# A change to a kernel

A Trainium2 kernel in raw Bass. Each change is traced through the code before it is run; then its result is given, and at the end why.

## The inputs

From the reference program:

~~~python
kernel_name = 'mk_macaron_d1_jaxref_r8_54efab'
_drawn_inputs = setup_inputs
def setup_inputs(seed: int=0):
    np.random.seed(seed)
    _w = jnp.asarray
    def _L0_attn_setup():
        import jax, jax.numpy as jnp
        import numpy as np
        B, S, D, H = (2, 256, 128, 16)
        HD = D // H
        def _rope_cos_sin(seq_len, head_dim, base=10000.0):
            i = jnp.arange(head_dim // 2, dtype=jnp.float32)
            theta = base ** (-2.0 * i / head_dim)
            m = jnp.arange(seq_len, dtype=jnp.float32)
            ang = jnp.outer(m, theta)
            return (jnp.cos(ang), jnp.sin(ang))
        def _apply_rope(x, cos, sin):
            xr = x[..., 0::2]
            xi = x[..., 1::2]
            c = cos[None, :, None, :]
            s = sin[None, :, None, :]
            out_r = xr * c - xi * s
            out_i = xr * s + xi * c
            return jnp.stack([out_r, out_i], axis=-1).reshape(x.shape)
        key = jax.random.key(seed)
        ks = jax.random.split(key, 7)
        sc = 1.0 / np.sqrt(D)
        return {'x': jax.random.normal(ks[0], (B, S, D), dtype=jnp.float32), 'wq_w': jax.random.normal(ks[1], (D, D), dtype=jnp.float32) * sc, 'wq_b': jax.random.normal(ks[2], (D,), dtype=jnp.float32) * 0.01, 'wk_w': jax.random.normal(ks[3], (D, D), dtype=jnp.float32) * sc, 'wk_b': jax.random.normal(ks[4], (D,), dtype=jnp.float32) * 0.01, 'wv_w': jax.random.normal(ks[5], (D, D), dtype=jnp.float32) * sc, 'wv_b': jax.random.normal(ks[6], (D,), dtype=jnp.float32) * 0.01}
    _L0_attn_in = _L0_attn_setup()
    def _L0_ffn_setup():
        import jax, jax.numpy as jnp
        import numpy as np
        key = jax.random.key(seed)
        k1, k2, k3, k4 = jax.random.split(key, 4)
        B, T, M = (4, 256, 128)
        E, F = (16, 512)
        x = jax.random.normal(k1, (B, T, M), dtype=jnp.float32) * 0.02
        Wg = jax.random.normal(k2, (M, E), dtype=jnp.float32) * 0.02
        w1 = jax.random.normal(k3, (E, M, F), dtype=jnp.float32) * 0.02
        w2 = jax.random.normal(k4, (E, F, M), dtype=jnp.float32) * 0.02
        return {'x': x, 'Wg': Wg, 'w1': w1, 'w2': w2}
    _L0_ffn_in = _L0_ffn_setup()
    _d = {'L0_attn_x': _L0_attn_in['x'], 'L0_attn_wq_w': _L0_attn_in['wq_w'], 'L0_attn_wq_b': _L0_attn_in['wq_b'], 'L0_attn_wk_w': _L0_attn_in['wk_w'], 'L0_attn_wk_b': _L0_attn_in['wk_b'], 'L0_attn_wv_w': _L0_attn_in['wv_w'], 'L0_attn_wv_b': _L0_attn_in['wv_b'], 'L0_ffn_Wg': _L0_ffn_in['Wg'], 'L0_ffn_w1': _L0_ffn_in['w1'], 'L0_ffn_w2': _L0_ffn_in['w2']}
    _x0 = _d['L0_attn_x']
    _d['L0_attn_x'] = jax.random.normal(jax.random.fold_in(jax.random.key(seed), 1), (8, 512, 128), dtype=_x0.dtype)
    del _x0
    return _d
def setup_inputs(seed=0):
    import zlib
    import numpy as np
    out = dict(_drawn_inputs(seed))
    spreads = {}
    factors = {'L0_attn_wq_b': 8.0,
     'L0_attn_wk_b': 8.0,
     'L0_attn_wv_b': 5.327,
     'L0_ffn_Wg': 8.0,
     'L0_ffn_w1': 8.0,
     'L0_ffn_w2': 8.0}
    for name, (base, spread) in spreads.items():
        noise = np.random.default_rng([zlib.crc32(name.encode()), seed]).standard_normal(out[name].shape)
        drawn = base * np.exp(spread * noise) if base else spread * noise
        out[name] = jnp.asarray(drawn.astype(out[name].dtype))
    for name, factor in factors.items():
        out[name] = (out[name] * factor).astype(out[name].dtype)
    return out
~~~

## The kernel

This version passes the check below. Parts that the changes do not touch are left out, as marked.

~~~python
from contextlib import ExitStack
import concourse.bass as bass
from concourse import mybir
ALU = mybir.AluOpType
ACT = mybir.ActivationFunctionType
AX = mybir.AxisListType
F32 = mybir.dt.float32
BF16 = mybir.dt.bfloat16
I32 = mybir.dt.int32
U32 = mybir.dt.uint32
P = 128
BATCH, SEQ, D = 8, 512, 128
TOKENS = BATCH * SEQ
TT = SEQ // P
EXPERTS, HID = 16, 512
# ... lines 16 to 19 left out
EPS = 1e-5
NOWHERE = 1 << 20
UNROLL = 4
class Steps:
    def __init__(self, eng, sem, start=0):
        self.eng, self.sem, self.start, self.n = eng, sem, start, 0
    def did(self, instruction):
        instruction.then_inc(self.sem, 1)
        self.n += 1
    def settle(self):
        self.eng.wait_ge(self.sem, self.start + self.n)
ROUTE_STEPS = 15
STAGES = 2
TILES = TOKENS // P
GROUP = 8
GROUPS = TILES // GROUP
TABLE = 2
# ... lines 37 to 47 stand in the diff
ALL_QUADS = BATCH * QUADS
PREPARED = 6
def macaron_block_kernel(nc, x, wq_t, wk_t, wv_t, qk_bias, v_bias, wg, w1, w2, rope, identity, count_mats,
                         expert_iota, token_number, out):
    SCALE = 1.0 / float(HEAD_DIM) ** 0.5
    with ExitStack() as ctx:
        def sb(name, shape, dt):
            return ctx.enter_context(nc.sbuf_tensor(name, shape, dt))
        def sem(name):
            return ctx.enter_context(nc.semaphore(name))
        y_rows = nc.dram_tensor("y_rows", (TOKENS + 1, D), F32).ap()
        slots = nc.dram_tensor("slots", (TOKENS, ROW), F32).ap()
        ident = sb("ident", [P, P], F32)
# ... lines 61 to 74 left out
        minus_half = sb("minus_half", [P, TT], F32)
# ... lines 76 to 80 left out
        first = sb("first", [P, TT], F32)
# ... lines 82 to 105 left out
        weight_of = sb("weight_of", [P, TILES], F32)
# ... lines 107 to 110 left out
        y_row_of = sb("y_row_of", [P, TILES], I32)
# ... lines 112 to 126 left out
        psum = ctx.enter_context(nc.psum_tensor("psum", [P, 8, 512], F32))
        consts_loaded = sem("consts_loaded")
        weights_loaded = sem("weights_loaded")
        w2_loaded = [sem(f"w2_loaded{c}") for c in range(EXPERTS // UNROLL)]
        x_loaded = [sem(f"x_loaded{g}") for g in range(GROUPS)]
        empty_ready = sem("empty_ready")
        slots_cleared = sem("slots_cleared")
        no_row_written = sem("no_row_written")
# ... lines 135 to 154 left out
        weights_ready = sem("weights_ready")
# ... lines 156 to 164 left out
        y_row_ready = sem("y_row_ready")
        slots_gathered = [sem(f"slots_gathered{k}") for k in range(UNROLL)]
        y_written = [sem(f"y_written{k}") for k in range(UNROLL)]
# ... lines 168 to 197 left out
        bias_sb = sb("bias_sb", [P, 4], F32)
        v_bias_sb = sb("v_bias_sb", [P, D], F32)
        rope_sb = sb("rope_sb", [P, 2, SEQ], F32)
        x1_rows = sb("x1_rows", [P, 4, TT, D], F32)
        prep_y = sb("prep_y", [P, 2, TT, D], F32)
        prep_stats = sb("prep_stats", [P, TT, 6], F32)
        prep_moments = sb("prep_moments", [P, TT, 2], F32)
        prep_spread = sb("prep_spread", [P, TT], F32)
        prep_rstd = sb("prep_rstd", [P, TT], F32)
        prep_xn = sb("prep_xn", [P, TT, D], F32)
        prep_xn_t = sb("prep_xn_t", [P, SEQ], F32)
        proj = sb("proj", [P, 4, SEQ], F32)
        turned = sb("turned", [P, 2, SEQ], F32)
        parts = sb("parts", [P, 2, 3, SEQ], BF16)
        v_flat = sb("v_flat", [P, 3, TT, D], F32)
        v_ring = sb("v_ring", [P, QUADS, TT, 4, 32], F32)
        q_ring = sb("q_ring", [P, QUADS, 2, SEQ], BF16)
        k_ring = sb("k_ring", [P, QUADS, 2, SEQ], BF16)
        ident_bf = sb("ident_bf", [P, P], BF16)
        neg_max = sb("neg_max", [P, 2, 2, UNITS], F32)
        shift_rest = sb("shift_rest", [P, 2, UNITS], F32)
        shift_parts = sb("shift_parts", [P, 2, 2, SHIFTS, UNITS], BF16)
        shift_t = sb("shift_t", [2 * SHIFTS * UNITS, P], BF16)
        probs = sb("probs", [P, TT, 4, SEQ], F32)
        out_t = sb("out_t", [P, SEQ], F32)
# ... lines 223 to 225 left out
        x_t = [probs[:, 2, 2 * s:2 * s + 2, :].rearrange("p a c -> p (a c)") for s in range(2)]
        marks = [probs[:, 3, 2 * s:2 * s + 2, :].rearrange("p a c -> p (a c)").bitcast(BF16)
                 .rearrange("p (t c) -> p t c", c=CAP) for s in range(2)]
# ... lines 229 to 234 stand in the diff
        prep_moments_ready = sem("prep_moments_ready")
        prep_rstd_ready = sem("prep_rstd_ready")
        prep_xn_ready = sem("prep_xn_ready")
        v_filled = sem("v_filled")
        ring_cleared = sem("ring_cleared")
        rope_step = sem("rope_step")
        roped = sem("roped")
        first_part_ready = sem("first_part_ready")
        rest_ready = sem("rest_ready")
        second_part_ready = sem("second_part_ready")
        parts_ready = sem("parts_ready")
        parts_written = [sem(f"parts_written{c}") for c in range(2)]
        quad_loaded = [sem(f"quad_loaded{g}") for g in range(QUADS)]
        shift_loaded = sem("shift_loaded")
# ... lines 249 to 253 left out
        shift_kept = sem("shift_kept")
        scores_placed = sem("scores_placed")
        scores_used = sem("scores_used")
        prep_placed = sem("prep_placed")
        prep_kept = sem("prep_kept")
# ... lines 259 to 288 left out
        def invert_group(pool, g):
            pool.wait_ge(all_moments_ready, g + 1)
            nc.gpsimd.tensor_tensor(all_rstd[:, group_tiles(g)], all_spread[:, group_tiles(g)], all_minus_half[:, :],
                                    ALU.pow).then_inc(all_rstd_ready, 1)
# ... lines 293 to 314 left out
        def choose_group(dve, steps, g):
# ... lines 316 to 321 left out
            nc.vector.tensor_tensor(below_of, logits, group_top[:, :].unsqueeze(2).broadcast_to([P, GROUP, EXPERTS]),
                                    ALU.subtract).then_inc(all_below_ready, 1)
# ... lines 324 to 336 left out
        def count_group(pe, g):
            bank, first = 4 + g % 2, GROUP * EXPERTS
            last = 2 * first
# ... lines 340 to 351 left out
        def place_group(dve, steps, g):
            bank, first = 4 + g % 2, GROUP * EXPERTS
# ... lines 354 to 359 left out
            nc.vector.tensor_tensor(carry[:, :], total, carry[:, :], ALU.add).then_inc(carried, 1)
# ... lines 361 to 386 left out
        def weigh_group(dve, g):
            dve.wait_ge(all_exp_ready, g + 1)
            nc.vector.tensor_reduce(group_sum[:, :], group_exp[:, :, :], AX.X, ALU.add).then_inc(sums_read, 1)
# ... lines 390 to 392 left out
            nc.vector.tensor_scalar(weight_of[:, group_tiles(g)], group_sum[:, :], 0.5, None, ALU.mult
                                    ).then_inc(weights_ready, 1)
# ... lines 395 to 404 left out
        def find_y_rows(pool, g):
# ... lines 406 to 410 left out
            nc.gpsimd.tensor_scalar(group_over[:, :], all_loc[:, tiles], float(CAP), float(2 * NO_ROW),
                                    ALU.is_ge, ALU.mult).then_inc(row_step, 1)
            pool.wait_ge(row_step, 4 * g + 2)
            nc.gpsimd.tensor_tensor(group_base[:, :], group_base[:, :], all_loc[:, tiles], ALU.add).then_inc(row_step, 1)
            pool.wait_ge(row_step, 4 * g + 3)
            nc.gpsimd.tensor_tensor(group_base[:, :], group_base[:, :], group_over[:, :], ALU.add).then_inc(row_step, 1)
            pool.wait_ge(row_step, 4 * g + 4)
            nc.gpsimd.tensor_scalar(y_row_of[:, tiles], group_base[:, :], float(NO_ROW), None, ALU.min
                                    ).then_inc(y_row_ready, 1)
# ... lines 420 to 430 left out
        def read_table(dve):
            table = psum[:, 6, 0:ST * TABLE * EXPERTS].rearrange("p (s i e) -> p s i e", s=ST, i=TABLE)
            dve.wait_ge(table_placed, GROUPS)
            nc.vector.tensor_copy(token_tile[:, :, :], table[:, :, 1, :]).then_inc(table_step, 1)
            dve.wait_ge(table_step, 1)
            nc.vector.scalar_tensor_tensor(token_of[:, :, :], token_tile[:, :, :], float(P), table[:, :, 0, :],
                                           ALU.mult, ALU.add).then_inc(table_ready, 1)
# ... lines 438 to 641 left out
        def keep_slots_turned(act, n, k):
            act.wait_ge(slot_xn_t_placed, n + 1)
            nc.scalar.copy(slot_xn_t[:, k % 2, :], psum[:, k % 2, 0:CAP]).then_inc(slot_xn_t_ready, 1)
# ... lines 645 to 650 left out
        def scatter_rows(pool, n):
            k = n % UNROLL
            pool.wait_ge(y_used, n + 1)
            for s in range(ST):
                pool.indirect_dma_start(
# ... lines 656 to 658 left out
                    oob_is_err=False).then_inc(rows_written[k], 16)
        def write_y(sp, n):
            k = n % UNROLL
            sp.wait_ge(y_used, n + 1)
            sp.dma_start(y_rows[n * CAP:(n + 1) * CAP, :].rearrange("(s p) c -> p s c", p=P), new_rows[:, k, :, 0:D]
                         ).then_inc(y_written[k], 16)
# ... lines 665 to 681 left out
        def pool_experts(pool):
            first, last = EXPERTS, 2 * EXPERTS
# ... lines 684 to 689 left out
        def pe_experts(pe, layer):
            first, last = layer * EXPERTS, (layer + 1) * EXPERTS
# ... lines 692 to 698 left out
        def act_experts(act, layer):
            first, last = layer * EXPERTS, (layer + 1) * EXPERTS
# ... lines 701 to 703 left out
            for n in range(first, last):
# ... lines 705 to 710 left out
                if n == 6:
                    act.wait_ge(empty_ready, 4)
                    act.dma_start(y_rows[TOKENS:TOKENS + 1, :], empty[0:1, 0:D]).then_inc(no_row_written, 16)
                    clear_slots(act)
        def dve_experts(dve, layer):
            first, last = layer * EXPERTS, (layer + 1) * EXPERTS
# ... lines 717 to 741 left out
        RING_ORDER = ring_order()
        RING_AT = {item: at for at, item in enumerate(RING_ORDER)}
        def ring_bank(item):
            return 2 + 2 * (RING_AT[item] % 3)
        def wait_ring(pe, item):
            if RING_AT[item] >= 3:
                kind, q, j = RING_ORDER[RING_AT[item] - 3]
                pe.wait_ge(scores_used if kind == "scores" else max_used, q * UNITS + j + 1)
# ... lines 750 to 762 left out
        def bench_order():
# ... lines 764 to 774 left out
            order += [((kind, n), 0) for kind, n in (("sums", ALL_QUADS - 1), ("tokens", BATCH - 1),
                                                     ("logits", BATCH - 1), ("counts", BATCH - 1))]
            return order
        def bench_done(what):
            kind, n = what[:2]
            if kind == "weighed":
                return o_kept, n + 1
            if kind == "shift":
                return shift_kept, n + 1
            if kind == "sums":
                return attended_ready, n + 1
            if kind == "tokens":
                return xn_t_ready, n + 1
            if kind == "logits":
# ... lines 789 to 795 stand in the diff
        def wait_bench(pe, what):
            at = BENCH_ORDER.index((what, BENCH[what])) if (what, BENCH[what]) in BENCH_ORDER else 0
            for earlier, bank in reversed(BENCH_ORDER[:at]):
                if bank == BENCH[what]:
                    pe.wait_ge(*bench_done(earlier))
                    return
        def load_x1(sp, n):
            if n >= 4:
# ... lines 804 to 825 stand in the diff
        def add_first_y(dve, n):
            wait_y(dve, n)
            for t in range(TT):
                i = nc.vector.scalar_tensor_tensor(x1_rows[:, n % 4, t, :], prep_y[:, n % 2, t, :],
# ... lines 830 to 835 stand in the diff
                                    weight_of[:, n * TT:(n + 1) * TT].unsqueeze(2).broadcast_to([P, TT, D]), ALU.mult
                                    ).then_inc(y_weighed, 1)
            pool.wait_ge(y_weighed, n - 1)
            nc.gpsimd.tensor_tensor(x1_rows[:, n % 4, :, :], x1_rows[:, n % 4, :, :], prep_y[:, n % 2, :, :], ALU.add
# ... lines 840 to 871 stand in the diff
            i.then_inc(prep_placed, 1)
        def prep_keep_turned(act, n):
# ... lines 874 to 880 stand in the diff
                             ).then_inc(prep_placed, 1)
        def keep_projection(act, n, c):
            act.wait_ge(prep_placed, n * PREPARED + 2 + c)
            if n > 0:
                act.wait_ge(roped, (n - 1) * 2 + 1 + c // 2)
# ... lines 886 to 892 stand in the diff
                                     wv_sb[:, :], start=True, stop=True)
            i.then_inc(prep_placed, 1)
        def keep_v(act, n):
            act.wait_ge(prep_placed, (n + 1) * PREPARED)
            if n >= 3:
                act.wait_ge(v_filled, (n - 2) * QUADS)
# ... lines 899 to 955 stand in the diff
                v_ring[:, g, :, :, 0:HEAD_DIM],
                v_flat[:, n % 3, :, 32 * g:32 * g + 32].rearrange("p t (h d) -> p t h d", h=4),
                v_bias_sb[:, 32 * g:32 * g + 32].rearrange("p (h d) -> p h d", h=4).unsqueeze(1)
                .broadcast_to([P, TT, 4, HEAD_DIM]), ALU.add).then_inc(v_filled, 1)
        def max_pair(pe, q, j):
            n, g = divmod(q, QUADS)
            pair, tile = divmod(j, TT)
            if j == 0:
                pe.wait_ge(quad_loaded[g], (n + 1) * 64)
            wait_ring(pe, ("max", q, j))
            for par in range(2):
                rows = slice(64 * par, 64 * par + ROWS)
                i = nc.tensor.matmul(psum[:, ring_bank(("max", q, j)) + par, :],
                                     q_ring[rows, g, pair, tile * P:(tile + 1) * P], k_ring[rows, g, pair, :],
                                     start=True, stop=True)
            i.then_inc(max_placed, 1)
        def take_max(dve, q, j):
# ... lines 973 to 975 left out
            dve.wait_ge(max_placed, q * UNITS + j + 1)
            nc.vector.tensor_reduce(neg_max[:, q % 2, :, j], psum[:, bank:bank + 2, :], AX.X, ALU.max,
                                    negate=True).then_inc(max_used, 1)
        def split_shift(pool, q):
            largest, parts_of = neg_max[:, q % 2, :, :], shift_parts[:, q % 2, :, :, :]
            pool.wait_ge(max_used, (q + 1) * UNITS)
# ... lines 982 to 990 left out
            nc.gpsimd.tensor_tensor(parts_of[:, :, 2, :], shift_rest[:, :, :], parts_of[:, :, 1, :], ALU.subtract
                                    ).then_inc(shift_ready, 1)
        def turn_shift(pe, q):
            pe.wait_ge(shift_ready, q + 1)
            wait_bench(pe, ("shift", q))
            nc.tensor.matmul(psum[0:2 * SHIFTS * UNITS, BENCH["shift", q], 0:P],
                             shift_parts[:, q % 2, :, :, :].rearrange("p a i j -> p (a i j)"), ident_bf[:, :],
                             start=True, stop=True).then_inc(shift_placed, 1)
        def keep_shift(act, q):
            act.wait_ge(shift_placed, q + 1)
# ... lines 1001 to 1012 stand in the diff
            if j == 0:
                pe.wait_ge(shift_loaded, (q + 1) * 32)
            wait_ring(pe, ("scores", q, j))
            for par in range(2):
                rows = slice(64 * par, 64 * par + ROWS + SHIFTS)
                i = nc.tensor.matmul(psum[:, ring_bank(("scores", q, j)) + par, :],
                                     k_ring[rows, g, pair, tile * P:(tile + 1) * P], q_ring[rows, g, pair, :],
                                     start=True, stop=True)
            i.then_inc(scores_placed, 1)
        def exponential(act, q, j):
            tile, pair = divmod(j, 2)
            bank = ring_bank(("scores", q, j))
            act.wait_ge(scores_placed, q * UNITS + j + 1)
            nc.scalar.activation(probs[:, tile, 2 * pair:2 * pair + 2, :], psum[:, bank:bank + 2, :], ACT.Exp, scale=SCALE
                                 ).then_inc(scores_used, 1)
        def weigh(pe, q, tile, half):
# ... lines 1029 to 1031 left out
            if half == 0:
                pe.wait_ge(scores_used, q * UNITS + 2 * tile + 2)
            columns = slice(half * (SEQ // 2), (half + 1) * (SEQ // 2))
# ... lines 1035 to 1040 left out
        def keep_sums(act, q):
            act.wait_ge(o_placed, q + 1)
            nc.scalar.copy(out_t[:, :], psum[:, BENCH["weighed", q], :]).then_inc(o_kept, 1)
# ... lines 1044 to 1050 left out
        def divide(dve, q):
# ... lines 1052 to 1056 left out
            if g == 0 and q > 0:
                dve.wait_ge(x2_ready, q // QUADS)
            nc.vector.tensor_tensor(
                attended[:, :, 32 * g:32 * g + 32].rearrange("p t (h d) -> p t h d", h=4), sums[:, :, :, 0:HEAD_DIM],
                weight[:, :, :].unsqueeze(3).broadcast_to([P, TT, 4, HEAD_DIM]), ALU.mult).then_inc(attended_ready, 1)
        def add_residual(eng, unit, b):
            s = b % 2
            eng.wait_ge(attended_ready, (b + 1) * QUADS)
            if b >= 2:
                eng.wait_ge(dispatched[s], 16 * TT * (b // 2))
            if b > 0:
                eng.wait_ge(x2_passed, b * 16)
# ... lines 1069 to 1074 left out
        def pe_batch(pe, b):
            uses = batch_bench(b)
            for g in range(QUADS):
                q = b * QUADS + g
                for j in range(UNITS):
# ... lines 1080 to 1082 left out
                    if (g, j) in uses:
                        kind, n = uses[g, j][:2]
# ... lines 1085 to 1107 left out
        def act_batch(act, b):
            uses = batch_bench(b)
            for g in range(QUADS):
                q = b * QUADS + g
                for j in range(UNITS):
# ... lines 1113 to 1115 left out
                    if (g, j) in uses:
                        kind, n = uses[g, j][:2]
# ... lines 1118 to 1202 left out
        attention_constants = [(wq_sb[:, :, :], wq_t), (wk_sb[:, :, :], wk_t), (wv_sb[:, :], wv_t),
                               (bias_sb[:, :], qk_bias), (v_bias_sb[:, :], v_bias.broadcast_to([P, D])),
                               (rope_sb[:, :, :], rope)]
        def load_x(sp, g):
            for half in range(2):
                first = (2 * g + half) * SEQ
                tiles = slice(g * GROUP + half * TT, g * GROUP + (half + 1) * TT)
# ... lines 1210 to 1220 left out
        def _(sp):
            for g in range(GROUPS):
# ... lines 1223 to 1225 left out
            for n in range(EXPERTS):
                load_w1(sp, n + UNROLL)
                write_y(sp, n)
                if n == 2:
                    for dst, src in attention_constants:
                        sp.dma_start(dst, src).then_inc(weights_loaded, 16)
# ... lines 1232 to 1244 stand in the diff
                sp.wait_ge(dispatched[s], 16 * TT * (BATCH // STAGES))
            for n in range(EXPERTS, EXPERTS + UNROLL):
                load_slots(sp, n)
# ... lines 1248 to 1253 left out
        def _(pool):
            nc.gpsimd.memset(all_minus_half[:, :], -0.5).then_inc(empty_ready, 1)
            nc.gpsimd.memset(minus_half[:, :], -0.5).then_inc(empty_ready, 1)
# ... lines 1257 to 1268 left out
            for g in range(GROUPS):
                fill_table_rhs(pool, g)
            pool.wait_ge(table_ready, 1)
# ... lines 1272 to 1289 stand in the diff
            scatter_tokens(pool, LAST_ROUTED, LAST_ROUTED % 2)
            pool.wait_ge(x2_passed, 16 * BATCH)
            pool_experts(pool)
        @block.vector
        def _(dve):
# ... lines 1295 to 1299 left out
            steps = Steps(dve, group_step)
            measure_group(dve, 0)
            centre_gate(dve)
            for g in range(0, GROUPS, 2):
# ... lines 1304 to 1308 left out
            nc.vector.memset(carry[:, :], 0.0).then_inc(route_step, 1)
            nc.vector.tensor_copy(ident_bf[:, :], ident[:, :])
            nc.vector.memset(k_ring[:, :, :, :], 1.0).then_inc(ring_cleared, 1)
# ... lines 1312 to 1324 stand in the diff
            attend_all(dve, dve_batch)
            divide(dve, LAST_QUAD)
            add_residual(dve, nc.vector, BATCH - 1)
            dve.wait_ge(x2_ready, BATCH)
            s = (BATCH - 1) % 2
            steps = Steps(dve, route_step, route_start(LAST_ROUTED))
            measure(dve, steps, s)
            choose(dve, steps, LAST_ROUTED, BENCH["logits", BATCH - 1])
            route(dve, steps, LAST_ROUTED, s, BENCH["counts", BATCH - 1], BATCH - 1)
            dve_experts(dve, 1)
        @block.scalar
        def _(act):
            for dst, src in routing_constants:
                act.dma_start(dst, src).then_inc(consts_loaded, 16)
            for g in range(GROUPS):
                keep_group(act, g)
# ... lines 1341 to 1352 stand in the diff
            gate_exponentials(act, LAST_ROUTED)
            act_experts(act, 1)
        @block.tensor
        def _(pe):
# ... lines 1357 to 1371 left out
            add_to_table(pe, 1)
            count_group(pe, 3)
            add_to_table(pe, 2)
# ... lines 1375 to 1390 stand in the diff
            for half in range(2):
                weigh(pe, LAST_QUAD, TT - 1, half)
            turn_sums(pe, LAST_QUAD)
            s = (BATCH - 1) % 2
            wait_bench(pe, ("tokens", BATCH - 1))
            turn_tokens(pe, LAST_ROUTED, s, BENCH["tokens", BATCH - 1])
            gate_logits(pe, LAST_ROUTED, s, BENCH["logits", BATCH - 1])
            wait_bench(pe, ("counts", BATCH - 1))
            count_places(pe, LAST_ROUTED, BENCH["counts", BATCH - 1])
            pe_experts(pe, 1)
def kernel(L0_attn_x, L0_attn_wq_w, L0_attn_wq_b, L0_attn_wk_w, L0_attn_wk_b, L0_attn_wv_w, L0_attn_wv_b,
# ... lines 1402 to 1406 left out
    quad, par, feat, pair = np.meshgrid(np.arange(QUADS), np.arange(2), np.arange(HEAD_DIM), np.arange(2),
# ... lines 1408 to 1443 left out
~~~

## The check

Each version is built for the chip and then run in the instruction-level simulator with its race detector on. The run must end, and the outputs must be finite and agree with the reference within bounds. A version can fail by a data race, a semaphore race, a deadlock, NaN or inf, wrong values, a read of memory that it has not written, or a refusal by the build. The simulator fills memory that was never written with NaN and refuses most reads of bytes that still belong to an earlier tile.

## Change 1, to the kernel above

~~~diff
--- before.py
+++ after.py
@@ -37,11 +37,13 @@
 NO_ROW = TOKENS
 HEADS, HEAD_DIM = 16, 8
 QUADS = HEADS // 4
-Q_PARTS = (0, 0, 0, 1, 1, 2)
-K_PARTS = (0, 1, 2, 0, 1, 0)
+Q_PARTS = (0, 0, 0, 1, 2, 1)
+K_PARTS = (1, 2, 0, 0, 0, 1)
 SLOTS = len(Q_PARTS)
-PART_SLOTS = (((0, 2, 1, 0), (3, 4, 1, 1), (5, 5, 1, 2)),
-              ((0, 3, 3, 0), (5, 5, 1, 0), (1, 4, 3, 1), (2, 2, 1, 2)))
+PARTS = 3
+HALF_BANKS = (0, 2)
+PART_SLOTS = (((0, 2, 1), (3, 5, 2), (4, 4, 1)),
+              ((2, 4, 1), (0, 5, 5), (1, 1, 1)))
 ROWS = SLOTS * HEAD_DIM
 SHIFTS = 3
 UNITS = 8
@@ -229,6 +231,13 @@
         qk_rows = nc.dram_tensor("qk_rows", (BATCH, 2, SLOTS, P, SEQ), BF16).ap()
         x1_loaded = [sem(f"x1_loaded{s}") for s in range(4)]
         y_gathered = [sem(f"y_gathered{s}") for s in range(2)]
+        half_gathered = [sem(f"half_gathered{h}") for h in range(2)]
+        half_step = sem("half_step")
+        half_moments_ready = sem("half_moments_ready")
+        half_rstd_ready = sem("half_rstd_ready")
+        sides_rotated = sem("sides_rotated")
+        half_xn_ready = sem("half_xn_ready")
+        half_placed = sem("half_placed")
         x1_ready = sem("x1_ready")
         y_weighed = sem("y_weighed")
         prep_stats_ready = sem("prep_stats_ready")
@@ -789,7 +798,7 @@
                 return below_ready, n + 1
             if kind == "counts":
                 return route_step, route_start(n) + 9
-            return prep_kept, n * PREPARED + {"turn": 1, "project": 2 + what[-1], "v": PREPARED}[kind]
+            return prep_kept, kept_before(n) + {"turn": 1, "project": 2 + what[-1], "v": PREPARED}[kind]
         BENCH_ORDER = bench_order()
         BENCH = dict(BENCH_ORDER)
         BENCH |= {("turn", 0): 2, ("v", 0): 7} | {("project", 0, c): 3 + c for c in range(4)}
@@ -804,22 +813,26 @@
                 sp.wait_ge(x2_ready, n - 3)
             sp.dma_start(x1_rows[:, n % 4, :, :], x[n * SEQ:(n + 1) * SEQ, :].rearrange("(t p) d -> p t d", p=P)
                          ).then_inc(x1_loaded[n % 4], 16)
+        def gather_y_tile(pool, n, t, gathered):
+            pool.indirect_dma_start(
+                out=prep_y[:, n % 2, t, :], out_offset=None, in_=y_rows[:, :],
+                in_offset=bass.IndirectOffsetOnAxis(ap=y_row_of[:, n * TT + t:n * TT + t + 1].bitcast(U32), axis=0),
+                bounds_check=TOKENS, oob_is_err=False).then_inc(gathered, 16)
         def gather_y(pool, n):
-            if n == 0:
-                pool.wait_ge(no_row_written, 16)
-                pool.wait_ge(y_row_ready, GROUPS)
-                for k in range(UNROLL):
-                    pool.wait_ge(y_written[k], 16 * (EXPERTS // UNROLL))
             if n >= 2:
                 pool.wait_ge(x1_ready, n - 1)
             for t in range(TT):
-                pool.indirect_dma_start(
-                    out=prep_y[:, n % 2, t, :], out_offset=None, in_=y_rows[:, :],
-                    in_offset=bass.IndirectOffsetOnAxis(ap=y_row_of[:, n * TT + t:n * TT + t + 1].bitcast(U32), axis=0),
-                    bounds_check=TOKENS, oob_is_err=False).then_inc(y_gathered[n % 2], 16)
+                gather_y_tile(pool, n, t, y_gathered[n % 2])
+        def gather_first_y(pool):
+            pool.wait_ge(no_row_written, 16)
+            pool.wait_ge(y_row_ready, GROUPS)
+            for k in range(UNROLL):
+                pool.wait_ge(y_written[k], 16 * (EXPERTS // UNROLL))
+            for t in range(TT):
+                gather_y_tile(pool, 0, t, half_gathered[t // 2])
         def wait_y(eng, n):
             eng.wait_ge(x1_loaded[n % 4], 16 * (n // 4 + 1))
-            eng.wait_ge(y_gathered[n % 2], 16 * TT * (n // 2 + 1))
+            eng.wait_ge(y_gathered[n % 2], 16 * TT * (n // 2 + n % 2))
             eng.wait_ge(weights_ready, GROUPS)
             if n > 0:
                 eng.wait_ge(x1_ready, n)
@@ -830,6 +843,58 @@
                                                    weight_of[:, n * TT + t:n * TT + t + 1], x1_rows[:, n % 4, t, :],
                                                    ALU.mult, ALU.add)
             i.then_inc(x1_ready, 1)
+        def add_half(dve, h):
+            if h == 0:
+                dve.wait_ge(x1_loaded[0], 16)
+                dve.wait_ge(weights_ready, GROUPS)
+            dve.wait_ge(half_gathered[h], 16 * 2)
+            for t in (2 * h, 2 * h + 1):
+                i = nc.vector.scalar_tensor_tensor(x1_rows[:, 0, t, :], prep_y[:, 0, t, :], weight_of[:, t:t + 1],
+                                                   x1_rows[:, 0, t, :], ALU.mult, ALU.add)
+            return i
+        def measure_half(dve, steps, h):
+            tiles = (2 * h, 2 * h + 1)
+            for t in tiles:
+                i = nc.vector.bn_stats(prep_stats[:, t, :], x1_rows[:, 0, t, :])
+            steps.did(i)
+            steps.settle()
+            for t in tiles:
+                i = nc.vector.bn_aggr(prep_moments[:, t, :], prep_stats[:, t, :])
+            steps.did(i)
+            steps.settle()
+            nc.vector.tensor_scalar(prep_spread[:, 2 * h:2 * h + 2], prep_moments[:, 2 * h:2 * h + 2, 1], EPS, None,
+                                    ALU.add).then_inc(half_moments_ready, 1)
+        def invert_half(pool, h):
+            pool.wait_ge(half_moments_ready, h + 1)
+            nc.gpsimd.tensor_tensor(prep_rstd[:, 2 * h:2 * h + 2], prep_spread[:, 2 * h:2 * h + 2],
+                                    minus_half[:, 0:2], ALU.pow).then_inc(half_rstd_ready, 1)
+        def normalize_half(dve, h):
+            dve.wait_ge(half_rstd_ready, h + 1)
+            for t in (2 * h, 2 * h + 1):
+                i = nc.vector.tensor_scalar(prep_xn[:, t, :], x1_rows[:, 0, t, :], prep_moments[:, t, 0:1],
+                                            prep_rstd[:, t:t + 1], ALU.subtract, ALU.mult)
+            return i
+        def turn_half(pe, h):
+            pe.wait_ge(half_xn_ready, h + 1)
+            for t in (2 * h, 2 * h + 1):
+                i = nc.tensor.transpose(psum[:, HALF_BANKS[h], t * P:(t + 1) * P], prep_xn[:, t, :], ident[:, :])
+            return i
+        def keep_half_turned(act, h):
+            columns = slice(2 * h * P, 2 * (h + 1) * P)
+            if h == 0:
+                act.wait_ge(half_placed, 1)
+            else:
+                act.wait_ge(prep_placed, 1)
+            return nc.scalar.copy(prep_xn_t[:, columns], psum[:, HALF_BANKS[h], columns])
+        def rotate_placed(dve, c, side):
+            at = 2 * c + side
+            dve.wait_ge(prep_placed, 2 + at)
+            nc.vector.scalar_tensor_tensor(proj[:, at, :], psum[:, BENCH["project", 0, at], :], bias_sb[:, at:at + 1],
+                                           rope_sb[:, side, :], ALU.add, ALU.mult).then_inc(sides_rotated, 1)
+        def add_rotated(dve, c):
+            dve.wait_ge(sides_rotated, 2 + 2 * c)
+            nc.vector.tensor_tensor(turned[:, c, :], proj[:, 2 * c, :], proj[:, 2 * c + 1, :], ALU.add
+                                    ).then_inc(roped, 1)
         def add_y(pool, n):
             wait_y(pool, n)
             nc.gpsimd.tensor_tensor(prep_y[:, n % 2, :, :], prep_y[:, n % 2, :, :],
@@ -840,32 +905,35 @@
                                     ).then_inc(x1_ready, 1)
         def prep_measure(dve, n):
             dve.wait_ge(x1_ready, n + 1)
-            if n > 0:
-                dve.wait_ge(prep_xn_ready, n)
+            if n == 1:
+                dve.wait_ge(half_xn_ready, 2)
+            else:
+                dve.wait_ge(prep_xn_ready, n - 1)
             for t in range(TT):
                 i = nc.vector.bn_stats(prep_stats[:, t, :], x1_rows[:, n % 4, t, :])
             i.then_inc(prep_stats_ready, 1)
-            dve.wait_ge(prep_stats_ready, n * 2 + 1)
+            dve.wait_ge(prep_stats_ready, n * 2 - 1)
             for t in range(TT):
                 i = nc.vector.bn_aggr(prep_moments[:, t, :], prep_stats[:, t, :])
             i.then_inc(prep_stats_ready, 1)
-            dve.wait_ge(prep_stats_ready, n * 2 + 2)
+            dve.wait_ge(prep_stats_ready, n * 2)
             nc.vector.tensor_scalar(prep_spread[:, :], prep_moments[:, :, 1], EPS, None, ALU.add
                                     ).then_inc(prep_moments_ready, 1)
         def prep_invert(pool, n):
-            pool.wait_ge(prep_moments_ready, n + 1)
+            pool.wait_ge(prep_moments_ready, n)
             nc.gpsimd.tensor_tensor(prep_rstd[:, :], prep_spread[:, :], minus_half[:, :], ALU.pow
                                     ).then_inc(prep_rstd_ready, 1)
         def prep_normalize(eng, unit, n):
-            eng.wait_ge(prep_rstd_ready, n + 1)
-            if n > 0:
-                eng.wait_ge(prep_placed, (n - 1) * PREPARED + 1)
+            eng.wait_ge(prep_rstd_ready, n)
+            eng.wait_ge(prep_placed, (n - 1) * PREPARED + 1)
             for t in range(TT):
                 i = unit.tensor_scalar(prep_xn[:, t, :], x1_rows[:, n % 4, t, :], prep_moments[:, t, 0:1],
                                        prep_rstd[:, t:t + 1], ALU.subtract, ALU.mult)
             i.then_inc(prep_xn_ready, 1)
+        def kept_before(n):
+            return 0 if n == 0 else 2 + (n - 1) * PREPARED
         def prep_turn(pe, n):
-            pe.wait_ge(prep_xn_ready, n + 1)
+            pe.wait_ge(prep_xn_ready, n)
             wait_bench(pe, ("turn", n))
             for t in range(TT):
                 i = nc.tensor.transpose(psum[:, BENCH["turn", n], t * P:(t + 1) * P], prep_xn[:, t, :], ident[:, :])
@@ -874,7 +942,7 @@
             act.wait_ge(prep_placed, n * PREPARED + 1)
             nc.scalar.copy(prep_xn_t[:, :], psum[:, BENCH["turn", n], :]).then_inc(prep_kept, 1)
         def project(pe, n, c):
-            pe.wait_ge(prep_kept, n * PREPARED + 1)
+            pe.wait_ge(prep_kept, kept_before(n) + 1)
             wait_bench(pe, ("project", n, c))
             w = (wq_sb, wk_sb)[c // 2][:, c % 2, :]
             nc.tensor.matmul(psum[:, BENCH["project", n, c], :], w, prep_xn_t[:, :], start=True, stop=True
@@ -886,7 +954,7 @@
             nc.scalar.activation(proj[:, c, :], psum[:, BENCH["project", n, c], :], ACT.Identity,
                                  bias=bias_sb[:, c:c + 1]).then_inc(prep_kept, 1)
         def project_v(pe, n):
-            pe.wait_ge(prep_kept, n * PREPARED + 1)
+            pe.wait_ge(prep_kept, kept_before(n) + 1)
             wait_bench(pe, ("v", n))
             for t in range(TT):
                 i = nc.tensor.matmul(psum[:, BENCH["v", n], t * D:(t + 1) * D], prep_xn_t[:, t * P:(t + 1) * P],
@@ -899,57 +967,61 @@
             nc.scalar.copy(v_flat[:, n % 3, :, :], psum[:, BENCH["v", n], :].rearrange("p (t d) -> p t d", t=TT)
                            ).then_inc(prep_kept, 1)
         def rotate(eng, unit, n, c):
-            eng.wait_ge(prep_kept, n * PREPARED + 3 + 2 * c)
+            eng.wait_ge(prep_kept, kept_before(n) + 3 + 2 * c)
             unit.tensor_tensor(proj[:, 2 * c, :], proj[:, 2 * c, :], rope_sb[:, 0, :], ALU.mult)
             unit.tensor_tensor(proj[:, 2 * c + 1, :], proj[:, 2 * c + 1, :], rope_sb[:, 1, :], ALU.mult
                                     ).then_inc(rope_step, 1)
-            eng.wait_ge(rope_step, n * 2 + (c + 1))
+            eng.wait_ge(rope_step, (n - 1) * 2 + (c + 1))
             unit.tensor_tensor(turned[:, c, :], proj[:, 2 * c, :], proj[:, 2 * c + 1, :], ALU.add
                                     ).then_inc(roped, 1)
-        def keep_first_part(eng, unit, n, c):
+        def keep_first_part(eng, copy, n, c):
             eng.wait_ge(roped, n * 2 + (c + 1))
             if n > 0:
-                eng.wait_ge(parts_written[c], n * (16 * len(PART_SLOTS[c])))
-            unit.tensor_copy(parts[:, c, 0, :], turned[:, c, :]).then_inc(first_part_ready, 1)
+                eng.wait_ge(parts_written[c], n * 16 * PARTS)
+            copy(parts[:, c, 0, :], turned[:, c, :]).then_inc(first_part_ready, 1)
         def take_rest(eng, unit, n, c):
             eng.wait_ge(first_part_ready, n * 2 + (c + 1))
             unit.tensor_tensor(turned[:, c, :], turned[:, c, :], parts[:, c, 0, :], ALU.subtract
                                     ).then_inc(rest_ready, 1)
-        def keep_second_part(eng, unit, n, c):
+        def keep_second_part(eng, copy, n, c):
             eng.wait_ge(rest_ready, n * 2 + (c + 1))
-            unit.tensor_copy(parts[:, c, 1, :], turned[:, c, :]).then_inc(second_part_ready, 1)
+            copy(parts[:, c, 1, :], turned[:, c, :]).then_inc(second_part_ready, 1)
         def keep_third_part(eng, unit, n, c):
             eng.wait_ge(second_part_ready, n * 2 + (c + 1))
             unit.tensor_tensor(parts[:, c, 2, :], turned[:, c, :], parts[:, c, 1, :], ALU.subtract
                                     ).then_inc(parts_ready, 1)
         def split(eng, unit, n, c):
-            keep_first_part(eng, unit, n, c)
+            keep_first_part(eng, unit.tensor_copy, n, c)
             take_rest(eng, unit, n, c)
-            keep_second_part(eng, unit, n, c)
+            keep_second_part(eng, unit.tensor_copy, n, c)
             keep_third_part(eng, unit, n, c)
-        def write_parts(sp, n, c):
-            sp.wait_ge(parts_ready, n * 2 + (c + 1))
-            for first, last, step, part in PART_SLOTS[c]:
-                count = (last - first) // step + 1
-                sp.dma_start(qk_rows[n, c, first:last + 1:step, :, :].rearrange("s f t -> f s t"),
-                             parts[:, c, part, :].unsqueeze(1).broadcast_to([P, count, SEQ])
-                             ).then_inc(parts_written[c], 16)
+        def write_part(eng, n, c, part):
+            eng.wait_ge((first_part_ready, second_part_ready, parts_ready)[part], n * 2 + (c + 1))
+            first, last, step = PART_SLOTS[c][part]
+            count = (last - first) // step + 1
+            eng.dma_start(qk_rows[n, c, first:last + 1:step, :, :].rearrange("s f t -> f s t"),
+                          parts[:, c, part, :].unsqueeze(1).broadcast_to([P, count, SEQ])
+                          ).then_inc(parts_written[c], 16)
+        def write_parts(eng, n, c):
+            for part in range(PARTS):
+                write_part(eng, n, c, part)
+        def load_side(eng, q, c):
+            n, g = divmod(q, QUADS)
+            eng.wait_ge(parts_written[c], (n + 1) * 16 * PARTS)
+            if q >= QUADS:
+                eng.wait_ge(scores_placed, (q - QUADS + 1) * UNITS)
+            for par in range(2):
+                ring = (q_ring, k_ring)[c][64 * par:64 * par + ROWS, g, :, :]
+                features = slice(16 * (2 * g + par), 16 * (2 * g + par + 1))
+                eng.dma_start(ring.rearrange("p h s -> p (h s)"),
+                              qk_rows[n, c, :, features, :].rearrange("s (d h) t -> s d (h t)", h=2)
+                              ).then_inc(quad_loaded[g], 16)
         def load_quad(sp, q):
-            n, g = divmod(q, QUADS)
             for c in range(2):
-                sp.wait_ge(parts_written[c], (n + 1) * (16 * len(PART_SLOTS[c])))
-            if q >= QUADS:
-                sp.wait_ge(scores_placed, (q - QUADS + 1) * UNITS)
-            for c in range(2):
-                for par in range(2):
-                    ring = (q_ring, k_ring)[c][64 * par:64 * par + ROWS, g, :, :]
-                    features = slice(16 * (2 * g + par), 16 * (2 * g + par + 1))
-                    sp.dma_start(ring.rearrange("p h s -> p (h s)"),
-                                 qk_rows[n, c, :, features, :].rearrange("s (d h) t -> s d (h t)", h=2)
-                                 ).then_inc(quad_loaded[g], 16)
+                load_side(sp, q, c)
         def fill_v(pool, q):
             n, g = divmod(q, QUADS)
-            pool.wait_ge(prep_kept, (n + 1) * PREPARED)
+            pool.wait_ge(prep_kept, kept_before(n + 1))
             if q >= QUADS:
                 pool.wait_ge(o_placed, q - QUADS + 1)
             nc.gpsimd.tensor_tensor(
@@ -1001,12 +1073,14 @@
             if q > 0:
                 act.wait_ge(shift_loaded, q * 32)
             nc.scalar.copy(shift_t[:, :], psum[0:2 * SHIFTS * UNITS, BENCH["shift", q], 0:P]).then_inc(shift_kept, 1)
+        def load_shift_side(eng, q, par):
+            eng.wait_ge(shift_kept, q + 1)
+            first = 64 * par + ROWS
+            eng.dma_start(q_ring[first:first + SHIFTS, q % QUADS, :, :],
+                          shift_t[par * SHIFTS * UNITS:(par + 1) * SHIFTS * UNITS, :]).then_inc(shift_loaded, 16)
         def load_shift(sp, q):
-            sp.wait_ge(shift_kept, q + 1)
             for par in range(2):
-                first = 64 * par + ROWS
-                sp.dma_start(q_ring[first:first + SHIFTS, q % QUADS, :, :],
-                             shift_t[par * SHIFTS * UNITS:(par + 1) * SHIFTS * UNITS, :]).then_inc(shift_loaded, 16)
+                load_shift_side(sp, q, par)
         def score_pair(pe, q, j):
             g = q % QUADS
             tile, pair = divmod(j, 2)
@@ -1232,13 +1306,13 @@
                 if n in (4, 6, 8):
                     load_x1(sp, n // 2 - 2)
             sp.wait_ge(ring_cleared, 2)
-            for c in range(2):
-                write_parts(sp, 0, c)
-            for q in range(3):
+            write_parts(sp, 0, 0)
+            load_side(sp, 0, 0)
+            for q in (1, 2):
                 load_quad(sp, q)
-            for c in range(2):
-                write_parts(sp, 1, c)
-            load_shift(sp, 0)
+            load_shift_side(sp, 0, 0)
+            write_parts(sp, 1, 0)
+            write_parts(sp, 1, 1)
             attend_all(sp, sp_batch)
             pass_x2(sp, BATCH - 1)
             for s in range(STAGES):
@@ -1272,18 +1346,23 @@
             pool_first_experts(pool)
             pool.wait_ge(slots_cleared, 16)
             pool.wait_ge(weights_loaded, 16 * len(attention_constants))
-            for n in range(2):
-                gather_y(pool, n)
-                prep_invert(pool, n)
+            gather_first_y(pool)
+            for h in range(2):
+                invert_half(pool, h)
+            gather_y(pool, 1)
+            prep_invert(pool, 1)
             gather_y(pool, 2)
-            pool.wait_ge(parts_ready, 2)
-            for c in range(2):
-                rotate(pool, nc.gpsimd, 1, c)
-                split(pool, nc.gpsimd, 1, c)
-            add_y(pool, 2)
             for q in range(QUADS):
                 fill_v(pool, q)
+            rotate(pool, nc.gpsimd, 1, 0)
+            keep_first_part(pool, nc.gpsimd.tensor_copy, 1, 0)
+            take_rest(pool, nc.gpsimd, 1, 0)
             split_shift(pool, 0)
+            keep_second_part(pool, nc.gpsimd.tensor_copy, 1, 0)
+            keep_third_part(pool, nc.gpsimd, 1, 0)
+            rotate(pool, nc.gpsimd, 1, 1)
+            split(pool, nc.gpsimd, 1, 1)
+            add_y(pool, 2)
             attend_all(pool, pool_batch)
             invert_deviation(pool, LAST_ROUTED, LAST_ROUTED % 2)
             scale_logits(pool, LAST_ROUTED, LAST_ROUTED % 2)
@@ -1312,13 +1391,28 @@
             nc.vector.memset(v_ring[:, :, :, :, HEAD_DIM:HEAD_DIM + 1], 1.0)
             nc.vector.memset(v_ring[:, :, :, :, HEAD_DIM + 1:], 0.0).then_inc(ring_cleared, 1)
             dve_experts(dve, 0)
-            for n in range(2):
-                add_first_y(dve, n)
-                prep_measure(dve, n)
-                prep_normalize(dve, nc.vector, n)
-            for c in range(2):
-                rotate(dve, nc.vector, 0, c)
-                split(dve, nc.vector, 0, c)
+            steps = Steps(dve, half_step)
+            steps.did(add_half(dve, 0))
+            steps.settle()
+            measure_half(dve, steps, 0)
+            add_half(dve, 1).then_inc(x1_ready, 1)
+            dve.wait_ge(x1_ready, 1)
+            measure_half(dve, steps, 1)
+            normalize_half(dve, 0).then_inc(half_xn_ready, 1)
+            normalize_half(dve, 1).then_inc(half_xn_ready, 1)
+            dve.wait_ge(weights_loaded, 16 * len(attention_constants))
+            rotate_placed(dve, 0, 0)
+            rotate_placed(dve, 0, 1)
+            add_rotated(dve, 0)
+            rotate_placed(dve, 1, 0)
+            take_rest(dve, nc.vector, 0, 0)
+            rotate_placed(dve, 1, 1)
+            keep_third_part(dve, nc.vector, 0, 0)
+            add_rotated(dve, 1)
+            split(dve, nc.vector, 0, 1)
+            add_first_y(dve, 1)
+            prep_measure(dve, 1)
+            prep_normalize(dve, nc.vector, 1)
             for q in range(2):
                 for j in range(UNITS):
                     take_max(dve, q, j)
@@ -1341,12 +1435,20 @@
                 load_w2(act, g)
             act_experts(act, 0)
             act.wait_ge(weights_loaded, 16 * len(attention_constants))
-            for n in range(2):
-                prep_keep_turned(act, n)
-                for c in range(4):
-                    keep_projection(act, n, c)
-                keep_v(act, n)
+            keep_half_turned(act, 0)
+            keep_half_turned(act, 1).then_inc(prep_kept, 1)
+            keep_first_part(act, nc.scalar.copy, 0, 0)
+            keep_second_part(act, nc.scalar.copy, 0, 0)
+            keep_v(act, 0)
+            act.wait_ge(ring_cleared, 2)
+            write_parts(act, 0, 1)
+            load_side(act, 0, 1)
+            prep_keep_turned(act, 1)
+            for c in range(4):
+                keep_projection(act, 1, c)
+            keep_v(act, 1)
             keep_shift(act, 0)
+            load_shift_side(act, 0, 1)
             attend_all(act, act_batch)
             keep_sums(act, LAST_QUAD)
             keep_turned(act, LAST_ROUTED, (BATCH - 1) % 2, BENCH["tokens", BATCH - 1])
@@ -1375,16 +1477,22 @@
             add_to_table(pe, 3)
             pe_experts(pe, 0)
             pe.wait_ge(weights_loaded, 16 * len(attention_constants))
-            for n in range(2):
-                prep_turn(pe, n)
-                for c in range(4):
-                    project(pe, n, c)
-                project_v(pe, n)
+            turn_half(pe, 0).then_inc(half_placed, 1)
+            turn_half(pe, 1).then_inc(prep_placed, 1)
+            for c in range(4):
+                project(pe, 0, c)
+            project_v(pe, 0)
             pe.wait_ge(ring_cleared, 2)
-            pe.wait_ge(prep_kept, PREPARED)
+            pe.wait_ge(prep_kept, kept_before(1))
+            pe.wait_ge(sides_rotated, 4)
+            prep_turn(pe, 1)
             for q in range(2):
                 for j in range(UNITS):
                     max_pair(pe, q, j)
+                    if (q, j) in ((0, 2), (0, 3), (0, 4), (0, 5)):
+                        project(pe, 1, j - 2)
+                    if (q, j) == (0, 6):
+                        project_v(pe, 1)
                     if (q, j) == (1, 1):
                         turn_shift(pe, 0)
             attend_all(pe, pe_batch)
~~~

### Trace

1. Hunks in order.
 - `Q_PARTS`, `K_PARTS`, `PART_SLOTS` re-laid; `PARTS = 3`, `HALF_BANKS = (0, 2)`.
 - Eight new semaphores, `half_gathered` to `half_placed`.
 - `bench_done` counts `prep_kept` from `kept_before(n)`.
 - `gather_first_y` uses `half_gathered`; `wait_y` recounts `y_gathered`.
 - New half functions for sequence 0: `prep_y`, `x1_rows`, `prep_*`, PSUM banks 0 and 2. `rotate_placed` reads banks 3 to 6.
 - `prep_*` thresholds and `rope_step` shift down by one sequence.
 - `write_part`, `load_side`, `load_shift_side` split the DMAs by part or side.
 - SP, Pool, DVE, ACT and PE programs are reordered; ACT issues side 1 of sequence 0.

2. Slot layout. Q: part 0 in slots 0..2; (3,5,2) gives 3 and 5, part 1; slot 4, part 2. This matches `(0, 0, 0, 1, 2, 1)`. K: 2..4 part 0; (0,5,5) gives slots 0 and 5 with count 5//5+1 = 2, part 1; slot 1, part 2. This matches `(1, 2, 0, 0, 0, 1)`. The pairs are 01, 02, 00, 10, 20, 11, the same six products as before. Each side makes three DMAs, so 48 per sequence equals `16 * PARTS`.

3. Gather counts. `gather_first_y` puts two DMAs on each `half_gathered[h]`; `add_half` waits 32, the full total. `y_gathered[0]` now starts with n=2. `16 * TT * (n // 2 + n % 2)` gives 64, 64, 128, 128 for n=1, 2, 3, 4, matching slots 1, 0, 1, 0. `gather_y(2)` overwrites `prep_y` slot 0 after `x1_ready` 1, put on the last instruction of `add_half(dve, 1)`; VectorE is strict FIFO, so half 0's adds are behind it too.

4. DVE half chain. `half_step` runs 1 (add), 2 (bn_stats), 3 (bn_aggr), each settled; half 1 uses `x1_ready` 1, then 4 and 5. So every read after a write on DVE has its wait, which the Trainium skill's VectorE page demands because the pipeline drain alone does not make one safe. `normalize_half` waits `half_rstd_ready` h+1 from Pool. Sequence 1 overwrites `prep_spread` only after DVE has waited for `half_rstd_ready` 2, so Pool's reads are over. `prep_xn` is overwritten after `prep_placed` 1, on `turn_half(1)`; matmuls complete in program order, covering half 0.

5. Can `turn_half(0)` hit bank 0 while ACT reads it in `keep_slots_turned`? It waits `half_xn_ready` 1. That follows `half_gathered[0]`, which follows `y_written[k]` at 64 for every k, hence `y_used` for all 16 experts, whose results consumed each turned slot. That data chain orders the last ACT read of banks 0 and 1 first. The middle expert lines are left out, but the result of expert 15 cannot exist before its turned slots.

6. Sequence 0 counts. `prep_placed`: `turn_half(1)` 1, projections 2..5, v 6; `rotate_placed` waits 2+at, so 2, 3, 4, 5. `prep_kept`: second half copy 1, `keep_v` 2; `kept_before(1)` is 2. Sequence 1: turned 3, projections 4..7, v 8; `kept_before(2)` is 8. `project(pe, 0, c)` waits 1, and ACT's strict queue puts the bank 0 copy before it. `rotate(1, c)` waits 5 and 7, correct.
 `rotate_placed` takes one PSUM tensor, one SBUF tensor and a pointer scalar, which VectorE allows; (psum+bias)*rope is the old arithmetic. DVE now waits for `weights_loaded` itself.

7. Banks before the ring. The first max pair writes 2 and 3. PE waits `kept_before(1)` = 2, clearing banks 0, 2 and 7, and `sides_rotated` 4, clearing 3..6. Projections of sequence 1 now fall between max pairs; could their banks be ring banks? `ring_bank` gives 2, 4, 6 plus par. The printed tail of `bench_order` uses bank 0, and special banks are added only for n=0; the body is left out. The order turn, project, v, shift on PE is unchanged, so `wait_bench` still looks back at earlier issues.

8. Split across ACT and DVE. `first_part_ready`: ACT makes 1; DVE makes 2 only after `take_rest` waited for 1; Pool makes 3 and 4. `second_part_ready`: ACT 1, then DVE 2 after `keep_third_part(0,0)` waited for 1. No threshold can be met by a different increment here. ACT copies `turned[0]` before `rest_ready`, and the in-place subtract waits for it.

9. Removed `pool.wait_ge(parts_ready, 2)`. What orders Pool's write of `turned[0]` for sequence 1 behind DVE's third-part read? Pool waits `prep_kept` 5, needing PE `project(1,1)`, behind `prep_turn(1)`, behind `prep_xn_ready` 1, which DVE raises after `split(dve, nc.vector, 0, 1)`. So the chain replaces it, and also places Pool's `roped` 3 after DVE's 2. `fill_v` reached earlier writes only columns `0:HEAD_DIM` of `v_ring`, which the memsets do not touch, and it stands behind them anyway: Pool has passed `prep_moments_ready` 1, from DVE after its memsets.
 `parts` reuse: Pool waits `parts_written[c]` 48, SP for c=0 and ACT for c=1.

10. Side DMAs. ACT waits `ring_cleared` 2, then `parts_written[1]` 48 before reading `qk_rows`. `quad_loaded[0]` gets 32 from SP and 32 from ACT; `max_pair` waits 64. `shift_loaded` gets 16+16; score waits 32, and `keep_shift(1)` waits 32 before reusing `shift_t`, so quad 1's increments cannot substitute.

11. Deadlock. SP now waits for `shift_kept` 1 before `write_parts(1, ...)`. That needs `turn_shift(0)` after max (1,1), whose quad 1 SP already loaded; Pool `split_shift(0)` after `rotate(1,0)` and `parts_written[0]` 48, already posted; and ACT through `keep_v(1)`, fed by PE after (0,6). None needs `write_parts(1)`. DVE reaches `take_max` after `prep_normalize(1)`, which needs Pool's `prep_invert(1)`, ahead of Pool's `fill_v`. PE's `project(1,0)` after (0,2) needs `prep_kept` 3 from ACT, which has by then waited on sequence 0 parts, on `ring_cleared` and on `prep_turn(1)`, which PE issues before the max pairs. No cycle.

12. Later sequences. For n=2, `prep_stats_ready` waits 3 and 4 after sequence 1's 1 and 2; `prep_rstd_ready` 2; `rope_step` 3 and 4. These agree. `keep_first_part` now takes `copy` rather than `unit`; `split` passes `unit.tensor_copy`. Batch callers are left out, and so is the full semaphore list, so neither is judged.

13. No printed line yields a fault. The riskiest access is Pool's write of `turned[0]` with its direct wait removed, closed by `eng.wait_ge(prep_kept, kept_before(n) + 3 + 2 * c)` through PE and DVE. The version is expected to pass, the unseen batch callers being the residual risk.

Verdict before the run: it passes the check (chance of passing: 79 in 100).

### Result

The version passed the check.

## Why change 1 passed

A near version deadlocked:

~~~text
DeadlockException: Deadlock detected!
simulate(): machine quiescent with 44 timeline(s) still parked — deadlock:
  core 0 I-160: parked on SemWait { wait: SyncWait { sync_type: semaphore, id: 229, ant_name: Some("shift_kept"), wait_mode: sem_ge_imm, wait_value: Some(1), wait_reg: None }, receive_overhead_ns: 0 }
  core 0 I-2547: parked on SemWait { wait: SyncWait { sync_type: semaphore, id: 208, ant_name: Some("prep_xn_ready"), wait_mode: sem_ge_imm, wait_value: Some(1), wait_reg: None }, receive_overhead_ns: 7 }
[cut]
~~~

From that version to this one:

~~~diff
--- before.py
+++ after.py
@@ -906,5 +906,8 @@
         def prep_measure(dve, n):
             dve.wait_ge(x1_ready, n + 1)
-            dve.wait_ge(prep_xn_ready, n)
+            if n == 1:
+                dve.wait_ge(half_xn_ready, 2)
+            else:
+                dve.wait_ge(prep_xn_ready, n - 1)
             for t in range(TT):
                 i = nc.vector.bn_stats(prep_stats[:, t, :], x1_rows[:, n % 4, t, :])
@@ -931,5 +934,5 @@
             return 0 if n == 0 else 2 + (n - 1) * PREPARED
         def prep_turn(pe, n):
-            pe.wait_ge(prep_xn_ready, n + 1)
+            pe.wait_ge(prep_xn_ready, n)
             wait_bench(pe, ("turn", n))
             for t in range(TT):
~~~

The change takes sequence 0 off the `prep_xn_ready` count: `normalize_half` signals `half_xn_ready` instead. The first `prep_xn_ready` increment therefore comes from `prep_normalize(dve, nc.vector, 1)`. Any threshold still counting sequence 0 would be one too high.

This version keeps the count right with `if n == 1: dve.wait_ge(half_xn_ready, 2)`, with `prep_xn_ready, n - 1` for later sequences, and with `pe.wait_ge(prep_xn_ready, n)` in `prep_turn`. At n=1, DVE waits for both half normalizations, which its own queue already holds, and PE waits for 1, which DVE then makes.

The near version kept `dve.wait_ge(prep_xn_ready, n)`. At n=1 DVE waits for 1, but the first producer stands later in DVE's own program, so it can never arrive. The message shows I-2547 parked on `prep_xn_ready` with value 1. Of the printed waits only this one asks for 1, since the old `prep_turn` asked for 2 at n=1. I-160, on `shift_kept` 1, is likely SP in `load_shift_side(sp, 0, 0)`, a consequence. The old `prep_turn` asked for 2 where only 1 can arrive before PE moves on; the cut message does not show it.

The rule comes from the code, with the message agreeing: a threshold must be reachable from increments that do not stand behind the wait.

The trace in hindsight. Steps 9 and 11 carry the verdict: `prep_turn(1)` stands behind `prep_xn_ready` 1, raised by DVE, and the SP, Pool, ACT and PE waits form no cycle. The near version's danger spot is `prep_measure(1)`; the trace never quotes its wait. Step 12 recounts `prep_stats_ready` 3 and 4, `prep_rstd_ready` 2 and `rope_step` 3 and 4 for n=2, but not `prep_xn_ready`, which is 1 in `prep_measure` and 2 in `prep_turn`.

Step 5 reasons through left-out expert lines and covers banks 0 and 1, not bank 2, which `turn_half(1)` writes. Step 7 leans on the left-out body of `bench_order`, and step 12 leaves the batch callers unjudged. The pass settles these for the simulator, not for the chip.

To carry over. When a change moves one iteration's work to a new semaphore, recount every wait on the old one for the first remaining iteration, and check that the increment it needs does not come later in the waiting engine's own program.
